# A change to a kernel

A Trainium2 kernel in Tile for eight cores. Each change is traced through the code before it is run; then its result is given, and at the end why.

## The reference

~~~python
import numpy as np
import jax
import jax.numpy as jnp
def _softmax(x, axis=-1):
    return jax.nn.softmax(x, axis=axis)
def _gelu(x):
    return jax.nn.gelu(x, approximate=True)
def _silu(x):
    return jax.nn.silu(x)
def _sigmoid(x):
    return jax.nn.sigmoid(x)
def _layernorm(x, axis=-1, eps=1e-5):
    m = jnp.mean(x, axis=axis, keepdims=True)
    v = jnp.var(x, axis=axis, keepdims=True)
    return (x - m) / jnp.sqrt(v + eps)
def _scatter_add(tgt, idx, src, axis=0):
    return tgt.at[idx].add(src)
def _segment_sum(src, seg, n):
    return jax.ops.segment_sum(src, seg, n)
kernel_name = 'mk_conv_seq_d1_conv_nhwc256_79adce'
def setup_float32(seed: int = 0):
    np.random.seed(seed)
    _w = jnp.asarray
    def _rec_inputs():
        import jax
        import jax.numpy as jnp
        _gk = jax.random.key(0)
        x = -0.0002928 + 1 * jax.random.normal(jax.random.fold_in(_gk, 1), (4, 64, 64, 256), jnp.float32)
        return x
    x = _rec_inputs()
    def _L0_conv_setup():
        import jax, jax.numpy as jnp
        import numpy as np
        key = jax.random.key(0)
        ks = jax.random.split(key, 8)
        B, W, H, C = (4, 64, 64, 256)
        C2 = C // 2
        s = 0.05
        x = jax.random.normal(ks[0], (B, W, H, C), dtype=jnp.float32)
        Wq = jax.random.normal(ks[1], (C, C2), dtype=jnp.float32) * s
        bq = jax.random.normal(ks[2], (C2,), dtype=jnp.float32) * s
        Wk = jax.random.normal(ks[3], (C, C2), dtype=jnp.float32) * s
        bk = jax.random.normal(ks[4], (C2,), dtype=jnp.float32) * s
        Wv = jax.random.normal(ks[5], (C, C), dtype=jnp.float32) * s
        bv = jax.random.normal(ks[6], (C,), dtype=jnp.float32) * s
        gamma = jnp.array([0.5], dtype=jnp.float32)
        return {'x': x, 'Wq': Wq, 'bq': bq, 'Wk': Wk, 'bk': bk, 'Wv': Wv, 'bv': bv, 'gamma': gamma}
    _L0_conv_all = _L0_conv_setup()
    _L0_conv_in = {k: v for k, v in _L0_conv_all.items() if k in ('Wq', 'bq', 'Wk', 'bk', 'Wv', 'bv', 'gamma', )}
    del _L0_conv_all
    return {
        "x": x,
        "L0_conv_Wq": _L0_conv_in["Wq"],
        "L0_conv_bq": _L0_conv_in["bq"],
        "L0_conv_Wk": _L0_conv_in["Wk"],
        "L0_conv_bk": _L0_conv_in["bk"],
        "L0_conv_Wv": _L0_conv_in["Wv"],
        "L0_conv_bv": _L0_conv_in["bv"],
        "L0_conv_gamma": _L0_conv_in["gamma"],
    }
def reference_float32(x, L0_conv_Wq, L0_conv_bq, L0_conv_Wk, L0_conv_bk, L0_conv_Wv, L0_conv_bv, L0_conv_gamma):
    import jax
    import jax.numpy as jnp
    def _L0_conv_ref(x, Wq, bq, Wk, bk, Wv, bv, gamma):
        import jax, jax.numpy as jnp
        import numpy as np
        B, W, H, C = x.shape
        N = W * H
        q = jnp.einsum('bwhc,cd->bwhd', x, Wq) + bq
        k = jnp.einsum('bwhc,cd->bwhd', x, Wk) + bk
        v = jnp.einsum('bwhc,cd->bwhd', x, Wv) + bv
        pq = q.reshape(B, -1, N)
        pk = k.reshape(B, -1, N)
        pv = v.reshape(B, -1, N)
        energy = jnp.einsum('bcn,bcm->bnm', pq, pk)
        attention = jax.nn.softmax(energy, axis=-1)
        out = jnp.einsum('bcm,bnm->bcn', pv, attention)
        out = out.reshape(B, W, H, C)
        return gamma * out + x
    def _gn(v, G=32, eps=1e-5):
        B_, H_, W_, C_ = v.shape
        g = v.reshape(B_, H_, W_, G, C_ // G)
        m = jnp.mean(g, axis=(1, 2, 4), keepdims=True)
        s = jnp.var(g, axis=(1, 2, 4), keepdims=True)
        return ((g - m) / jnp.sqrt(s + eps)).reshape(v.shape)
    def _ln_c(v, eps=1e-6):
        m = jnp.mean(v, axis=-1, keepdims=True)
        s = jnp.var(v, axis=-1, keepdims=True)
        return (v - m) / jnp.sqrt(s + eps)
    def _ln_t(v, eps=1e-5):
        m = jnp.mean(v, axis=-1, keepdims=True)
        s = jnp.var(v, axis=-1, keepdims=True)
        return (v - m) / jnp.sqrt(s + eps)
    def _to_tokens(v):
        B_, H_, W_, C_ = v.shape
        return v.reshape(B_, H_ * W_, C_)
    def _from_tokens(t, like):
        return t.reshape(like.shape)
    x = _L0_conv_ref(x, L0_conv_Wq, L0_conv_bq, L0_conv_Wk, L0_conv_bk, L0_conv_Wv, L0_conv_bv, L0_conv_gamma)
    return x
def setup_inputs():
    return {k: jnp.asarray(v).astype(jnp.bfloat16) for k, v in setup_float32(0).items()}
def reference(**inputs):
    out = reference_float32(**{k: v.astype(jnp.float32) for k, v in inputs.items()})
    return jax.tree.map(lambda v: v.astype(jnp.bfloat16), out)
~~~

## The kernel

This version passes the check below.

~~~python
from concourse import bass, masks, mybir
from concourse import replica_groups as RG
from concourse.libnrt import PhysicalAddress
F32 = mybir.dt.float32
I32 = mybir.dt.int32
BF16 = mybir.dt.bfloat16
ACTF = mybir.ActivationFunctionType
ALU = mybir.AluOpType
AX = mybir.AxisListType
ET = mybir.EngineType
CHUNKS = [(0, 512), (512, 512), (1024, 512), (1536, 256), (1792, 256)]
NP = 14
R_MAX = 2.0**80
R_MIN = 2.0**-60
def input_shard_spec():
    return {"x": (("core_a", "core_b"), None, None, None)}
def _peer(arm, r):
    base = arm.logical - arm.logical % 8
    me = RG.logical_to_physical_core_id(arm.logical, arm.node_id_4)
    to = RG.logical_to_physical_core_id(base + r, arm.node_id_4)
    pa = PhysicalAddress.from_phys(to)
    mask = RG.get_dma_mask_from_physical(me, to)
    return dict(pid=pa.pnc, routing_id=arm.pa.rid, dma_engine_mask=mask)
def _n_engines(arm, src, dst):
    base = arm.logical - arm.logical % 8
    a = RG.logical_to_physical_core_id(base + src, arm.node_id_4)
    b = RG.logical_to_physical_core_id(base + dst, arm.node_id_4)
    return bin(RG.get_dma_mask_from_physical(a, b)).count("1")
def kernel(tc, ins, outs):
    nc = tc.nc
    x, out = ins["x"], outs[0]
    xf = x[:, :, :, :].flatten()
    nch = len(CHUNKS)
    h_v = nc.vector.partition_id() % 2
    h_a = nc.scalar.partition_id() % 2
    with (
        tc.sbuf_pool(name="const", bufs=1) as cp,
        tc.sbuf_pool(name="work", bufs=1) as wp,
        tc.psum_pool(name="ps", bufs=2) as pp,
    ):
        ones = cp.tile([128, 512], BF16, name="ones")
        nc.vector.memset(ones[:], 1.0)
        one1 = cp.tile([1, 1], F32, name="one1")
        nc.vector.memset(one1[:], 1.0)
        ident = cp.tile([128, 128], BF16, name="ident")
        masks.make_identity(nc, ident[:])
        xl = cp.tile([128, 2, 8, 256], BF16, name="xl")
        xsrc = xf.rearrange("(c g k j e) -> c g k j e", c=128, g=2, k=2, j=8)
        xr = cp.tile([128, 2, 2, 1024], BF16, name="xr")
        xrsrc = xf.rearrange("(c g a k e) -> c g a k e", c=128, g=2, a=2, k=2)
        wqk = cp.tile([128, 2, 256], BF16, name="wqk")
        wv = cp.tile([128, 2, 256], BF16, name="wv")
        bqk = cp.tile([128, 256], BF16, name="bqk")
        bvt = cp.tile([128, 2], BF16, name="bvt")
        gam = cp.tile([128, 1], BF16, name="gam")
        bvf = cp.tile([128, 2], F32, name="bvf")
        gamf = cp.tile([128, 1], F32, name="gamf")
        for arm in tc.SwitchCoreId([ET.SP], n=128):
            k = arm.logical % 2
            for g in range(2):
                for q in range(2):
                    nc.sync.dma_start(
                        out=xl[:, g, 4 * q : 4 * q + 4, :], in_=xsrc[:, g, k, 4 * q : 4 * q + 4, :]
                    )
            nc.sync.dma_start(out=wv[:], in_=ins["L0_conv_Wv"][:, :].rearrange("(k p) d -> p k d", p=128))
        nc.scalar.dma_start(out=wqk[:, :, 0:128], in_=ins["L0_conv_Wq"][:, :].rearrange("(k p) d -> p k d", p=128))
        nc.scalar.dma_start(out=wqk[:, :, 128:256], in_=ins["L0_conv_Wk"][:, :].rearrange("(k p) d -> p k d", p=128))
        nc.scalar.dma_start(out=bqk[:, 128:256], in_=ins["L0_conv_bk"][:].partition_broadcast(128))
        nc.gpsimd.dma_start(out=bqk[:, 0:128], in_=ins["L0_conv_bq"][:].partition_broadcast(128))
        nc.gpsimd.dma_start(
            out=bvt[:], in_=ins["L0_conv_bv"][:].rearrange("(k p) -> p k", p=128), allow_slow_non_contiguous=True
        )
        nc.gpsimd.dma_start(out=gam[:], in_=ins["L0_conv_gamma"][:].partition_broadcast(128))
        tl = cp.tile([1, 1], F32, name="tl")
        nc.scalar.activation(out=tl[:], in_=one1[:], func=ACTF.Exp)
        xT = cp.tile([128, 2, 2, 8, 128], BF16, name="xT")
        Q = cp.tile([128, 16, 128], BF16, name="Q")
        Ks = cp.tile([128, 128], BF16, name="Ks")
        Kall = cp.tile([128, 2, 2, 8, 128], BF16, name="Kall")
        Vq = [cp.tile([128, 2, 4, 2, 256], BF16, name=f"V{q}") for q in range(2)]
        units = [(ci, 0, 2) for ci in range(nch - 1)] + [(nch - 1, 0, 1), (nch - 1, 1, 1)]
        recv = [cp.tile([128, 8, gn, CHUNKS[ci][1]], BF16, name=f"recv{i}") for i, (ci, _, gn) in enumerate(units)]
        Kt = Kall[:, :, :, :, :].rearrange("c g h j d -> c (g h j) d")
        lim = cp.tile([128, 2, nch], F32, name="lim")
        flag = cp.tile([128, 16], BF16, name="flag")
        fall = cp.tile([128, 8, 16], BF16, name="fall")
        fint = cp.tile([128, 1], I32, name="fint")
        def vt(rho):
            h, j, e = rho // 16, rho % 16 // 2, rho % 2
            return Vq[j // 4][:, h, j % 4, e, :]
        Qf = Q[:].rearrange("c j d -> c (j d)")
        ov = ovs = out[:, :, :, :].rearrange("b w h c -> b (w h c)").rearrange(
            "b (c g a k n) -> c b k g a n", c=128, g=2, a=2, k=2
        )
        with tc.collective(
            replica_groups=[list(range(8))],
            shared_outs=[Kall[:], Vq[0][:], Vq[1][:], fall[:]] + [t[:] for t in recv],
            sems=5 + len(units),
        ) as cc, tc.manual_schedule(engines={ET.PE, ET.DVE, ET.Activation}):
            def ps_e(shape, dt=F32):
                return pp.tile(shape, dt, name="e", tag="e", bufs=2)
            def ps_a(shape, dt=F32):
                return pp.tile(shape, dt, name="a", tag="a", bufs=2)
            warm = ps_a([128, 512])
            for i in range(8):
                nc.tensor.matmul(warm[:], lhsT=ones[:, 0:128], rhs=ones[:], start=True, stop=True)
            def tr(q, g):
                first = q == 0 and g == 0
                ps = (ps_e if first else ps_a)([128, 2, 4, 128], BF16)
                for k in range(2):
                    for j in range(4):
                        nc.tensor.transpose(
                            out=ps[:, k, j, :], in_=xl[:, g, 4 * q + j, k * 128 : (k + 1) * 128], identity=ident[:]
                        )
                dst = xT[:, :, g, 4 * q : 4 * q + 4, :]
                if first:
                    nc.vector.tensor_copy(out=dst, in_=ps[:])
                else:
                    nc.scalar.copy(out=dst, in_=ps[:])
            bb = bqk[:].rearrange("c (a d) -> c a d", a=2)
            def proj(ps, g, js, c0, c1):
                for i, j in enumerate(js):
                    for k in range(2):
                        nc.tensor.matmul(
                            ps[:, i, :],
                            lhsT=xT[:, k, g, j, :],
                            rhs=wqk[:, k, c0:c1],
                            start=k == 0,
                            stop=k == 1,
                        )
            def kput(ps, g, j0, nj):
                nc.vector.tensor_tensor(
                    out=Kall[:, g, bass.ds(h_v, 1), j0 : j0 + nj, :].rearrange("c o j d -> c (o j) d"),
                    in0=ps,
                    in1=bb[:, 1:2, :].to_broadcast([128, nj, 128]),
                    op=ALU.add,
                )
            def qput(ps, g, q):
                i0 = g * 8 + 4 * q
                nc.vector.tensor_tensor(
                    out=Q[:, i0 : i0 + 4, :], in0=ps, in1=bb[:, 0:1, :].to_broadcast([128, 4, 128]), op=ALU.add
                )
            def qproj(g, q):
                ps = ps_a([128, 4, 128])
                proj(ps, g, range(4 * q, 4 * q + 4), 0, 128)
                qput(ps[:], g, q)
            def vproj(jp, e, dve=False):
                ps = ps_a([128, 2, 256])
                for jj in range(2):
                    for k in range(2):
                        nc.tensor.matmul(
                            ps[:, jj, :],
                            lhsT=wv[:, k, e * 128 : (e + 1) * 128],
                            rhs=xT[:, k, :, 2 * jp + jj, :],
                            start=k == 0,
                            stop=k == 1,
                        )
                jl = 2 * jp % 4
                dst = Vq[jp // 2][:, bass.ds(h_v if dve else h_a, 1), jl : jl + 2, e, :].rearrange(
                    "p o j c -> p (o j) c"
                )
                if dve:
                    nc.vector.tensor_scalar(
                        out=dst, in0=ps[:], scalar1=bvf[:, e : e + 1], scalar2=None, op0=ALU.add
                    )
                else:
                    nc.scalar.activation(out=dst, in_=ps[:], func=ACTF.Identity, bias=bvt[:, e : e + 1])
            def send_k(g):
                for arm in tc.SwitchCoreId([ET.Pool], n=128):
                    r = arm.logical % 8
                    cc.remote_dma(Kall[:, g, r % 2], Kall[:, g, r % 2], remote_sem=cc.sems[g], **_peer(arm, r ^ 1))
                    cc.wait_inc(cc.sems[g], _n_engines(arm, r ^ 1, r), acquire=[Kall[:, g, 1 - r % 2]])
            def send_v(q):
                for arm in tc.SwitchCoreId([ET.Pool], n=128):
                    r = arm.logical % 8
                    v = Vq[q]
                    cc.remote_dma(v[:, r % 2], v[:, r % 2], remote_sem=cc.sems[2 + q], **_peer(arm, r ^ 1))
                    if q:
                        for a in range(2):
                            nc.gpsimd.dma_start(out=xr[:, :, a, :], in_=xrsrc[:, :, a, r % 2, :])
                    cc.wait_inc(cc.sems[2 + q], _n_engines(arm, r ^ 1, r), acquire=[v[:, 1 - r % 2]])
            mx = wp.tile([128, 1], BF16, name="mx")
            m1 = wp.tile([1, 1], BF16, name="m1")
            nshift = cp.tile([128, 1], F32, name="nshift")
            tr(0, 0)
            tr(1, 0)
            ps = ps_e([128, 4, 256])
            proj(ps, 0, range(4), 0, 256)
            qput(ps[:, :, 0:128], 0, 0)
            nc.vector.tensor_tensor(out=Ks[:], in0=ps[:, 0, 128:256], in1=bb[:, 1, :], op=ALU.add)
            kput(ps[:, :, 128:256], 0, 0, 4)
            tr(0, 1)
            ps = ps_e([128, 4, 128])
            proj(ps, 0, range(4, 8), 128, 256)
            kput(ps[:], 0, 4, 4)
            send_k(0)
            tr(1, 1)
            pse = ps_a([128, 512])
            nc.tensor.matmul(pse[:], lhsT=Ks[:], rhs=Qf[:, 0:512], start=True, stop=True)
            nc.vector.reduce_max(out=mx[:], in_=pse[:], axis=AX.X)
            ps = ps_e([128, 8, 128])
            proj(ps[:, 0:4, :], 1, range(4), 128, 256)
            vproj(0, 0)
            proj(ps[:, 4:8, :], 1, range(4, 8), 128, 256)
            psm = ps_a([1, 128], BF16)
            nc.tensor.transpose(out=psm[:], in_=mx[:], identity=ident[:])
            nc.vector.reduce_max(out=m1[:], in_=psm[:], axis=AX.X)
            vproj(0, 1)
            psb = ps_a([128, 1])
            nc.tensor.matmul(psb[:], lhsT=ones[0:1, 0:128], rhs=m1[:], start=True, stop=True)
            nc.vector.tensor_scalar(out=nshift[:], in0=psb[:], scalar1=-1.0, scalar2=None, op0=ALU.mult)
            kput(ps[:], 1, 0, 8)
            send_k(1)
            nc.vector.tensor_copy(out=bvf[:], in_=bvt[:])
            nc.vector.tensor_copy(out=gamf[:], in_=gam[:])
            fill = [
                lambda: vproj(1, 0),
                lambda: (vproj(1, 1, True), send_v(0)),
                lambda: vproj(2, 0, True),
                lambda: vproj(2, 1, True),
                lambda: vproj(3, 0, True),
                lambda: (vproj(3, 1, True), send_v(1)),
                lambda: qproj(0, 1),
                lambda: qproj(1, 0),
                lambda: qproj(1, 1),
            ]
            steps = []
            for ci, (n0, w) in enumerate(CHUNKS):
                T = 1024 // w
                for t in range(0, 32, T):
                    steps.append((ci, n0, w, T, t))
            P, acc, acs, pair, rinv = {}, {}, {}, {}, {}
            sfin = {}
            todo = []
            def emit_e(i):
                ci, n0, w, T, t = steps[i]
                ps = ps_e([128, T, w])
                for u in range(T):
                    nc.tensor.matmul(ps[:, u, :], lhsT=Kt[:, t + u, :], rhs=Qf[:, n0 : n0 + w], start=True, stop=True)
                p = wp.tile([128, T, w], BF16, name="p", tag="p", bufs=NP)
                nc.scalar.activation(out=p[:], in_=ps[:], func=ACTF.Exp, bias=nshift[:, 0:1], scale=1.0)
                P[i] = p
                if t // T % 2:
                    todo.append((i + (4 if i < 12 else 0), i))
            def emit_adds(i):
                ci, n0, w, T, t = steps[i]
                j = t // T
                p = P[i]
                pr = wp.tile([128, T, w], BF16, name="pr", tag="pr", bufs=2)
                nc.vector.tensor_tensor(out=pr[:], in0=P[i - 1][:], in1=p[:], op=ALU.add)
                if j == 1:
                    pair[ci] = pr
                    return
                if j == 3:
                    acs[ci] = wp.tile([128, T, w], F32, name="acs", tag="acs", bufs=2)
                src = pair[ci] if j == 3 else acs[ci]
                nc.vector.tensor_tensor(out=acs[ci][:], in0=src[:], in1=pr[:], op=ALU.add)
                if t + T == 32:
                    cur, m = acs[ci], T
                    while m > 1:
                        m //= 2
                        nxt = wp.tile([128, m, w], BF16 if m == 1 else F32, name="fold", tag=f"fold{m}", bufs=2)
                        nc.vector.tensor_tensor(out=nxt[:], in0=cur[:, 0:m, :], in1=cur[:, m : 2 * m, :], op=ALU.add)
                        cur = nxt
                    sfin[i + 4] = (ci, cur, w)
            def emit_sum(ci, sb, w):
                ps = ps_e([128, w])
                nc.tensor.matmul(ps[:], lhsT=ones[:, 0:128], rhs=sb[:, 0, :], start=True, stop=True)
                s = wp.tile([128, w], F32, name="s", tag="s", bufs=2)
                nc.scalar.copy(out=s[:], in_=ps[:])
                r = wp.tile([128, w], F32, name="rinv", tag="rinv", bufs=2)
                nc.vector.reciprocal(out=r[:], in_=s[:])
                rinv[ci] = r
                nc.vector.tensor_reduce(out=lim[:, 0, ci : ci + 1], in_=r[:], axis=AX.X, op=ALU.max)
                nc.vector.tensor_reduce(out=lim[:, 1, ci : ci + 1], in_=r[:], axis=AX.X, op=ALU.min)
                if ci == nch - 1:
                    send_flag()
            def send_flag():
                ok = wp.tile([128, 2, nch], F32, name="ok")
                nc.vector.tensor_scalar(out=ok[:, 0, :], in0=lim[:, 0, :], scalar1=R_MAX, scalar2=None, op0=ALU.is_le)
                nc.vector.tensor_scalar(out=ok[:, 1, :], in0=lim[:, 1, :], scalar1=R_MIN, scalar2=None, op0=ALU.is_ge)
                okm = wp.tile([128, 1], F32, name="okm")
                nc.vector.tensor_reduce(out=okm[:], in_=ok[:], axis=AX.XY, op=ALU.min)
                nc.vector.tensor_scalar(
                    out=flag[:], in0=okm[:].to_broadcast([128, 16]), scalar1=0.5, scalar2=None, op0=ALU.is_lt
                )
                sem = cc.sems[4 + len(units)]
                cc.remote_dma_broadcast_einops(fall[:], flag[:], remote_sem=sem, repeat="R p f -> S p R f")
                cc.wait_inc(sem, 16, acquire=[fall[:]])
            def finish_unit(ui):
                ci, g0, gn = units[ui]
                n0, w = CHUNKS[ci]
                rc = recv[ui]
                o = wp.tile([128, gn, w], F32, name="o", tag="o", bufs=2)
                nc.vector.scalar_tensor_tensor(
                    out=o[:], in0=acc[ci, g0][:, g0 : g0 + gn, 0:w], scalar=gam[:, 0:1],
                    in1=rinv[ci][:].unsqueeze(1).to_broadcast([128, gn, w]),
                    op0=ALU.mult, op1=ALU.mult,
                )
                a0, nn = n0 // 1024, n0 % 1024
                nc.vector.tensor_tensor(
                    out=rc[:, 0], in0=o[:], in1=xr[:, g0 : g0 + gn, a0, nn : nn + w], op=ALU.add
                )
                final = ui == len(units) - 1
                for arm in tc.SwitchCoreId([ET.Pool, ET.SP] + ([ET.Activation] if final else []), n=128):
                    r = arm.logical % 8
                    if r != 0:
                        cc.remote_dma(rc[:, r], rc[:, 0], remote_sem=cc.sems[4 + ui], **_peer(arm, 0))
                    else:
                        cc.wait_inc(
                            cc.sems[4 + ui],
                            sum(_n_engines(arm, s, 0) for s in range(1, 8)),
                            acquire=[rc[:, 1:8]],
                        )
                        for g in range(gn):
                            for k in range(2):
                                eng = nc.scalar if final and k else nc.sync
                                eng.dma_start(
                                    out=ov[:, :, k, g0 + g, a0, nn : nn + w],
                                    in_=rc[:, :, g, :].rearrange("c (b k) n -> c b k n", k=2)[:, :, k, :],
                                )
            def av_mm(i, g):
                ci, n0, w, T, t = steps[i]
                for u in range(T):
                    nc.tensor.matmul(
                        acc[ci, g][:, g, 0:w],
                        lhsT=vt(t + u)[:, g * 128 : (g + 1) * 128],
                        rhs=P[i][:, u, :],
                        start=(t + u == 0),
                        stop=(t + u == 31),
                    )
            av = []
            for i, (ci, n0, w, T, t) in enumerate(steps):
                if ci < nch - 1:
                    av.append((i, (0, 1), ci if t + T == 32 else None))
            last = [i for i, s in enumerate(steps) if s[0] == nch - 1]
            for g in range(2):
                for i in last:
                    av.append((i, (g,), nch - 1 + g if i == last[-1] else None))
            def emit_av(a):
                i, gs, ui = av[a]
                ci, t = steps[i][0], steps[i][4]
                if t == 0 and gs[0] == 0:
                    acc[ci, 0] = acc[ci, 1] = ps_a([128, 2, 512])
                if t == 0 and gs[0] == 1:
                    acc[ci, 1] = ps_a([128, 2, 512])
                for g in gs:
                    av_mm(i, g)
                if ui is not None:
                    finish_unit(ui)
            n = len(steps)
            a = 0
            for i in range(n):
                emit_e(i)
                if i in sfin:
                    emit_sum(*sfin.pop(i))
                if i < len(fill):
                    fill[i]()
                while todo and todo[0][0] <= i:
                    emit_adds(todo.pop(0)[1])
                lag = 5 if i < 12 else 6 if i < 22 else 7 if i < 32 else 8 if i < 42 else 9
                if i - a >= lag:
                    emit_av(a)
                    a += 1
            left = a
            while a < len(av):
                if sfin and a - left >= 5:
                    emit_sum(*sfin.pop(min(sfin)))
                emit_av(a)
                a += 1
            fm = wp.tile([128, 1], F32, name="fm")
            nc.vector.tensor_reduce(out=fm[:], in_=fall[:], axis=AX.XY, op=ALU.max)
            nc.vector.tensor_copy(out=fint[:], in_=fm[:])
        redo = nc.values_load(fint[0:1, 0:1], min_val=0, max_val=1)
        with tc.If(redo > 0):
            every = nc.dram_tensor("every", [8, 128, 2, 2048], BF16)
            so = wp.tile([128, 2, 16, 128], BF16, name="so")
            Kf = Kall[:].rearrange("c g h j d -> c (g h j d)")
            xv = xr[:].rearrange("c g a (i d) -> c g (a i) d", d=128)
            with tc.For_i(0, 16, 1) as i:
                qd = wp.tile([128, 128], BF16, name="qd")
                nc.vector.tensor_copy(out=qd[:], in_=Q[:, bass.ds(i, 1), :].rearrange("c o d -> c (o d)"))
                mxs = wp.tile([128, 4], F32, name="mxs")
                sums = wp.tile([128, 4], F32, name="sums")
                nmax = wp.tile([128, 1], F32, name="nmax")
                tot = wp.tile([128, 1], F32, name="tot")
                pn = wp.tile([128, 4, 1024], BF16, name="pn")
                def energies(k):
                    ps = pp.tile([128, 2, 512], F32, name="e", tag="e", bufs=2)
                    for u in range(2):
                        m0 = k * 1024 + u * 512
                        nc.tensor.matmul(ps[:, u, :], lhsT=qd[:], rhs=Kf[:, m0 : m0 + 512], start=True, stop=True)
                    return ps
                for k in range(4):
                    nc.vector.tensor_reduce(out=mxs[:, k : k + 1], in_=energies(k)[:], axis=AX.XY, op=ALU.max)
                nc.vector.tensor_reduce(out=tot[:], in_=mxs[:], axis=AX.X, op=ALU.max)
                nc.vector.tensor_scalar(out=nmax[:], in0=tot[:], scalar1=-1.0, scalar2=None, op0=ALU.mult)
                for k in range(4):
                    nc.scalar.activation(
                        out=pn[:, k, :], in_=energies(k)[:].rearrange("p u m -> p (u m)"), func=ACTF.Exp,
                        bias=nmax[:, 0:1], scale=1.0, accum_out=sums[:, k : k + 1],
                    )
                rs = wp.tile([128, 1], F32, name="rs")
                nc.vector.tensor_reduce(out=tot[:], in_=sums[:], axis=AX.X, op=ALU.add)
                nc.vector.reciprocal(out=rs[:], in_=tot[:])
                for k in range(4):
                    nc.vector.tensor_scalar(
                        out=pn[:, k, :], in0=pn[:, k, :], scalar1=rs[:, 0:1], scalar2=None, op0=ALU.mult
                    )
                av = pp.tile([128, 2, 512], F32, name="a", tag="a", bufs=2)
                for k in range(4):
                    tp = pp.tile([128, 8, 128], BF16, name="e", tag="e", bufs=2)
                    for u in range(8):
                        nc.tensor.transpose(out=tp[:, u, :], in_=pn[:, k, u * 128 : (u + 1) * 128], identity=ident[:])
                    pt = wp.tile([128, 8, 128], BF16, name="pt", tag="pt", bufs=2)
                    nc.scalar.copy(out=pt[:], in_=tp[:])
                    for u in range(8):
                        rho = 8 * k + u
                        for g in range(2):
                            nc.tensor.matmul(
                                av[:, g, 0:128],
                                lhsT=vt(rho)[:, g * 128 : (g + 1) * 128],
                                rhs=pt[:, u, :],
                                start=rho == 0,
                                stop=rho == 31,
                            )
                ag = wp.tile([128, 2, 128], F32, name="ag")
                nc.vector.tensor_scalar(
                    out=ag[:], in0=av[:, :, 0:128], scalar1=gamf[:, 0:1], scalar2=None, op0=ALU.mult
                )
                nc.vector.tensor_tensor(
                    out=so[:, :, bass.ds(i, 1), :].rearrange("c g o d -> c g (o d)"),
                    in0=ag[:],
                    in1=xv[:, :, bass.ds(i, 1), :].rearrange("c g o d -> c g (o d)"),
                    op=ALU.add,
                )
            sf = so[:].rearrange("c g i d -> c g (i d)")
            with tc.collective(replica_groups=[list(range(8))], shared_outs=[every[:]], sems=1) as c2:
                inc = c2.remote_dma_broadcast_einops(
                    every[:], sf, remote_sem=c2.sems[0], repeat="R c g n -> S R c g n"
                )
                print("inc", inc)
                c2.wait_inc(c2.sems[0], 16, acquire=[every[:]])
            ea = every[:].rearrange("r c g (a n) -> r c g a n", a=2)
            for r in range(8):
                for g in range(2):
                    nc.sync.dma_start(
                        out=ovs[:, r // 2, r % 2, g, :, :], in_=ea[r, :, g, :, :]
                    )
~~~

## The check

Each version is built for the chip and then run in the instruction-level simulator with its race detector on. The run must end, and the outputs must be finite and agree with the reference within bounds. A version can fail by a data race, a semaphore race, a deadlock, NaN or inf, wrong values, a read of memory that it has not written, or a refusal by the build. The simulator fills memory that was never written with NaN and refuses most reads of bytes that still belong to an earlier tile. Tile gives a tile its slot at its first write; tiles of one tag take their slots in the order in which the code first writes them, while other ready work may be reordered; a deadlock over slots is found when the kernel is built. The race detector takes semaphore waits and drains, with what follows from them, as order. Queue order serves between TensorE's matmuls and transposes, except in the row-tile case below; on another engine it does not order a compute instruction's write after an earlier compute instruction's read, whatever the distance. It also counts as data races, when nothing orders them, two engines on one PSUM bank and 32-partition quadrant, reads included; two matmuls from different row tiles of one tiling mode into one bank and quadrant; and two Pool instructions in which different Q7 cores both read or both write the same 16 partitions, the cores being counted from each operand's start partition. A wait on an engine's compute instruction covers its earlier compute instructions. Most reads of SBUF or PSUM bytes last written under another tensor's name are refused, padding included.

## Change 1, to the kernel above

~~~diff
--- before.py
+++ after.py
@@ -10,8 +10,8 @@
 ET = mybir.EngineType
 CHUNKS = [(0, 512), (512, 512), (1024, 512), (1536, 256), (1792, 256)]
 NP = 14
-R_MAX = 2.0**80
-R_MIN = 2.0**-60
+S_MIN = 2.0**-80
+S_MAX = 2.0**100
 def input_shard_spec():
     return {"x": (("core_a", "core_b"), None, None, None)}
 def _peer(arm, r):
@@ -55,6 +55,9 @@
         gam = cp.tile([128, 1], BF16, name="gam")
         bvf = cp.tile([128, 2], F32, name="bvf")
         gamf = cp.tile([128, 1], F32, name="gamf")
+        tiny = cp.tile([128, 1], F32, name="tiny")
+        nc.gpsimd.memset(tiny[:], 1e-35)
+        sh = cp.tile([128, 1], F32, name="sh")
         for arm in tc.SwitchCoreId([ET.SP], n=128):
             k = arm.logical % 2
             for g in range(2):
@@ -81,7 +84,7 @@
         units = [(ci, 0, 2) for ci in range(nch - 1)] + [(nch - 1, 0, 1), (nch - 1, 1, 1)]
         recv = [cp.tile([128, 8, gn, CHUNKS[ci][1]], BF16, name=f"recv{i}") for i, (ci, _, gn) in enumerate(units)]
         Kt = Kall[:, :, :, :, :].rearrange("c g h j d -> c (g h j) d")
-        lim = cp.tile([128, 2, nch], F32, name="lim")
+        lim = cp.tile([128, 16], F32, name="lim")
         flag = cp.tile([128, 16], BF16, name="flag")
         fall = cp.tile([128, 8, 16], BF16, name="fall")
         fint = cp.tile([128, 1], I32, name="fint")
@@ -208,7 +211,9 @@
             vproj(0, 1)
             psb = ps_a([128, 1])
             nc.tensor.matmul(psb[:], lhsT=ones[0:1, 0:128], rhs=m1[:], start=True, stop=True)
-            nc.vector.tensor_scalar(out=nshift[:], in0=psb[:], scalar1=-1.0, scalar2=None, op0=ALU.mult)
+            nc.vector.tensor_scalar(out=sh[:], in0=psb[:], scalar1=-2.0, scalar2=80.0, op0=ALU.mult, op1=ALU.add)
+            nc.vector.tensor_scalar(out=nshift[:], in0=psb[:], scalar1=-1.0, scalar2=16.0, op0=ALU.mult, op1=ALU.add)
+            nc.vector.tensor_tensor(out=nshift[:], in0=nshift[:], in1=sh[:], op=ALU.min)
             kput(ps[:], 1, 0, 8)
             send_k(1)
             nc.vector.tensor_copy(out=bvf[:], in_=bvt[:])
@@ -264,21 +269,26 @@
                         cur = nxt
                     sfin[i + 4] = (ci, cur, w)
             def emit_sum(ci, sb, w):
-                ps = ps_e([128, w])
-                nc.tensor.matmul(ps[:], lhsT=ones[:, 0:128], rhs=sb[:, 0, :], start=True, stop=True)
+                ps = ps_e([128, 2, 512])
+                nc.tensor.matmul(ps[:, 0, 0:w], lhsT=ones[:, 0:128], rhs=sb[:, 0, :], start=True, stop=True)
+                nb, b0 = w // 128, CHUNKS[ci][0] // 128
+                for b in range(nb):
+                    nc.tensor.matmul(
+                        ps[:, 1, b : b + 1], lhsT=sb[:, 0, b * 128 : (b + 1) * 128], rhs=ones[:, 0:1],
+                        start=True, stop=True,
+                    )
                 s = wp.tile([128, w], F32, name="s", tag="s", bufs=2)
-                nc.scalar.copy(out=s[:], in_=ps[:])
+                nc.scalar.activation(out=s[:], in_=ps[:, 0, 0:w], func=ACTF.Identity, bias=tiny[:, 0:1])
+                nc.scalar.copy(out=lim[:, b0 : b0 + nb], in_=ps[:, 1, 0:nb])
                 r = wp.tile([128, w], F32, name="rinv", tag="rinv", bufs=2)
                 nc.vector.reciprocal(out=r[:], in_=s[:])
                 rinv[ci] = r
-                nc.vector.tensor_reduce(out=lim[:, 0, ci : ci + 1], in_=r[:], axis=AX.X, op=ALU.max)
-                nc.vector.tensor_reduce(out=lim[:, 1, ci : ci + 1], in_=r[:], axis=AX.X, op=ALU.min)
                 if ci == nch - 1:
                     send_flag()
             def send_flag():
-                ok = wp.tile([128, 2, nch], F32, name="ok")
-                nc.vector.tensor_scalar(out=ok[:, 0, :], in0=lim[:, 0, :], scalar1=R_MAX, scalar2=None, op0=ALU.is_le)
-                nc.vector.tensor_scalar(out=ok[:, 1, :], in0=lim[:, 1, :], scalar1=R_MIN, scalar2=None, op0=ALU.is_ge)
+                ok = wp.tile([128, 2, 16], F32, name="ok")
+                nc.vector.tensor_scalar(out=ok[:, 0, :], in0=lim[:], scalar1=S_MIN, scalar2=None, op0=ALU.is_ge)
+                nc.vector.tensor_scalar(out=ok[:, 1, :], in0=lim[:], scalar1=S_MAX, scalar2=None, op0=ALU.is_le)
                 okm = wp.tile([128, 1], F32, name="okm")
                 nc.vector.tensor_reduce(out=okm[:], in_=ok[:], axis=AX.XY, op=ALU.min)
                 nc.vector.tensor_scalar(
@@ -368,9 +378,11 @@
                     emit_sum(*sfin.pop(min(sfin)))
                 emit_av(a)
                 a += 1
-            fm = wp.tile([128, 1], F32, name="fm")
+            fm = wp.tile([128, 1], BF16, name="fm")
             nc.vector.tensor_reduce(out=fm[:], in_=fall[:], axis=AX.XY, op=ALU.max)
-            nc.vector.tensor_copy(out=fint[:], in_=fm[:])
+            psf = ps_e([1, 1])
+            nc.tensor.matmul(psf[:], lhsT=fm[:], rhs=ones[:, 0:1], start=True, stop=True)
+            nc.vector.tensor_scalar(out=fint[0:1, :], in0=psf[:], scalar1=0.5, scalar2=None, op0=ALU.is_gt)
         redo = nc.values_load(fint[0:1, 0:1], min_val=0, max_val=1)
         with tc.If(redo > 0):
             every = nc.dram_tensor("every", [8, 128, 2, 2048], BF16)
@@ -436,10 +448,9 @@
                 )
             sf = so[:].rearrange("c g i d -> c g (i d)")
             with tc.collective(replica_groups=[list(range(8))], shared_outs=[every[:]], sems=1) as c2:
-                inc = c2.remote_dma_broadcast_einops(
+                c2.remote_dma_broadcast_einops(
                     every[:], sf, remote_sem=c2.sems[0], repeat="R c g n -> S R c g n"
                 )
-                print("inc", inc)
                 c2.wait_inc(c2.sems[0], 16, acquire=[every[:]])
             ea = every[:].rearrange("r c g (a n) -> r c g a n", a=2)
             for r in range(8):
~~~

### Trace

1. The diff in order.
- Constants: `R_MAX`/`R_MIN` on the reciprocal become `S_MIN`/`S_MAX` on the sum.
- New `tiny` [128,1] F32, set by a Pool memset, and new `sh` [128,1] F32.
- `lim` goes from [128,2,5] to [128,16].
- `nshift` is now made by three DVE instructions; two read `psb` (tag a) and one works in place.
- `emit_sum`: the tag e tile becomes [128,2,512]. `nb` column matmuls go into its second bank, `s` gets a bias, an ACT copy fills `lim`, and two DVE reduces go.
- `send_flag`: `ok` becomes [128,2,16] and compares sums.
- Tail: `fm` becomes BF16, a new tag e tile `psf` [1,1] takes one matmul, and DVE writes `fint[0:1, :]`.
- The redo branch drops `print` and the name `inc`.

2. Are `R_MAX` or `R_MIN` still named anywhere? Their only uses were the two `ok` lines, which now use `S_MIN` and `S_MAX`. `inc` was only printed, and the wait count was already the literal 16.

3. Who writes `tiny`? `nc.gpsimd.memset(tiny[:], 1e-35)` covers all 128 partitions of an SBUF tile, before the collective. 1e-35 lies above the smallest normal fp32, about 1.18e-38. The reader is the ACT `Identity` with `bias=tiny[:, 0:1]`, a [128,1] pointer operand. Reader and writer name the same tile, so Tile puts a semaphore between Pool and ACT. The memset depends on nothing, so no cycle can pass through it.

4. The shift. `sh` = 80 − 2m; `nshift` = 16 − m, then min(16 − m, 80 − 2m). `psb` is fp32 [128,1], fully written by the K=1 matmul. Each DVE instruction has one PSUM tensor input at most, and the `min` reads two SBUF tiles starting at partition 0. The Trainium skill ("VectorE: DVE Perf Modes") warns that same-engine read-after-write is unsafe without a semaphore. Here the dependency runs through named tiles, and `manual_schedule` fixes order without naming any semaphore, so Tile's tracking supplies the wait. In-place elementwise `tensor_tensor` has no 2-port mode and its addresses coincide exactly.

5. Does the new shift overflow? q and k entries have deviation about 0.05·16 = 0.8, so energies over 128 channels have deviation about 0.64·11.3 = 7.2. The sampled max m over 128×512 pairs is near 35. Then 16 − 35 = −19 and 80 − 70 = 10, giving −19. A global max near 50 gives exp(31), about 2^45. A row whose max is 18 gives a sum near e^-1 or more. Both lie inside 2^-80 to 2^100, and V-weighted sums stay far below fp32 max. The same shift enters numerator and denominator, so it cancels. Adding 1e-35 leaves such a sum unchanged. `redo` should be 0.

6. `emit_sum`, PSUM shape. [128,2,512] F32 is 4096 B per partition, two banks, the size tag e already has through `ps_e([128, 4, 256])`. Tags e and a take 2·2 + 2·2 = 8 banks as before. `ps[:, 0, 0:w]` lies in the first bank and `ps[:, 1, b]` in the second.

7. Column matmuls. `sb` is the last fold, where `BF16 if m == 1` holds. At w=512, T=2 the first fold has m=1; at w=256, T=4 the folds are 2, then 1. So `sb` is [128,1,w] bf16. For b=0, lhsT is [128,128] and rhs `ones[:, 0:1]` is [128,1], giving [128,1]: partition p holds the sum for column n0+b·128+p. For b=3, columns 384..511 stay within 512. Both operands are bf16.

8. Can successive `start=True` matmuls in one bank spoil earlier columns? The Trainium skill ("PSUM — Partial Sum Buffer") says the flag clears bits, not data, over the bank. Each group here is one matmul with disjoint columns and nothing accumulates later, so columns 0..nb−1 all keep their values.

9. A bank conflict? ACT may read bank 0 for `s` while PE is writing bank 1. Those are different banks. The `lim` copy reads bank 1 and depends on every column matmul, the last being b = nb−1; no PE write to that bank follows until the slot is released, which awaits both ACT reads.

10. `lim` coverage: b0 = 0, 4, 8, 12, 14 and nb = 4, 4, 4, 2, 2, so columns 0..15 are written exactly once. `send_flag` runs only for ci = 4. Is ci = 4 the last summed? `pop(min(sfin))` and the loop's `i in sfin` take keys in step order, so yes. The reads of all 16 columns therefore follow all writes in emission order and depend on them.

11. `ok`: both halves [128,16] are filled before the XY min. `okm` now differs by partition, where it once was uniform. Does a fault on partition 57 still reach partition 0? `fall` carries `flag` per partition, `fm` takes the max over cores and 16 columns, and the matmul `lhsT=fm[:]`, `rhs=ones[:, 0:1]` sums over 128 partitions. The `is_gt 0.5` turns any positive count into 1. Every core gets all eight flags, so all take the same branch.

12. Tail legality. `fm` [128,1] bf16 is a max output, exact for 0 or 1 and no accumulation. `psf` [1,1] is fp32 at partition 0. DVE reads it and writes int32 to SBUF `fint[0:1, :]`, and `values_load` reads only `fint[0:1, 0:1]`; unwritten partitions 1..127 are never read. The matmul in PE order comes after all AV matmuls, and `fm` waits only on `fall`'s acquire, which hangs on `flag` from earlier work. No loop of waits forms. The tag e slot it needs was last held by the e tiles of energies and sums, all consumed by ACT.

13. Neighbours. The removed reduces only read `r`; `r` is still released by `finish_unit`. The fold1 tile is now read by up to five matmuls instead of one, all in `emit_sum`, and fold1 has two slots. ACT gains one short copy fed by PE work queued ahead of the next energy matmul, so the PE and ACT orders agree.

14. Space. Const large tiles: 1024 + 256 + 16384 + 2048 + 512 + 8192 + 4096 + 256 + 8192 + 16384 + 65536 = 122880 B. Work: p 28672, pr 4096, acs 8192, fold2 4096, fold1 2048, s 4096, rinv 4096, o 8192 = 63488. Redo: so 8192, qd 256, pn 8192, pt 4096, ag 1024 = 21760. Together 208128. Small tiles at 32 B granularity add about 1000, of which this change brings near 128 (`tiny` 32, `sh` 32, `ok` 64; `lim` stays at 64). About 209200 against about 208 KiB leaves some 3.6 KB.

15. Weighing. No step led to a fault. The riskiest new access is the second bank of the `emit_sum` tile, written column by column and copied into `lim`. It is closed by `b0 = CHUNKS[ci][0] // 128` covering all 16 columns, and by the single-matmul groups that only clear bits. The non-uniform flag is closed by the `psf` matmul. The version should pass.

Verdict before the run: it passes the check (chance of passing: 90 in 100).

### Result

The version passed the check.

## Why change 1 passed

A near version produced NaN or inf:

~~~text
concourse.bass_interp.WorkerFailure: Worker process crashed during simulation: 1 (exit code 1), 2 (exit code 1), 5 (exit code 1), 6 (exit code 1), 7 (exit code 1), 8 (exit code 1)
Worker 1 raised bass_rust.NonfiniteError: dt.float32@e_1424_set:[[1024, 128], [1, 1024]]_acted has 131072 nonfinite elements, 100%
(The other workers' errors are in this exception's `raised`, and on stderr.)
~~~

From that version to this one (the hunks that bear on the fault; 6 others are left out):

~~~diff
--- before.py
+++ after.py
@@ -209,5 +212,7 @@
             psb = ps_a([128, 1])
             nc.tensor.matmul(psb[:], lhsT=ones[0:1, 0:128], rhs=m1[:], start=True, stop=True)
-            nc.vector.tensor_scalar(out=nshift[:], in0=psb[:], scalar1=-1.0, scalar2=200.0, op0=ALU.mult, op1=ALU.add)
+            nc.vector.tensor_scalar(out=sh[:], in0=psb[:], scalar1=-2.0, scalar2=80.0, op0=ALU.mult, op1=ALU.add)
+            nc.vector.tensor_scalar(out=nshift[:], in0=psb[:], scalar1=-1.0, scalar2=16.0, op0=ALU.mult, op1=ALU.add)
+            nc.vector.tensor_tensor(out=nshift[:], in0=nshift[:], in1=sh[:], op=ALU.min)
             kput(ps[:], 1, 0, 8)
             send_k(1)
~~~

The change could most easily have broken at the exponent's bias. Every `Exp` in `emit_e` uses `nshift`, taken from a sampled maximum m, and the result must stay inside fp32. The code now computes 16 − m and 80 − 2m and keeps the lower with `op=ALU.min`; the second is lower only above m = 64. By the reference's scales, energies deviate by about 7.2 and m is likely near 35, so `nshift` is about −19. A global maximum near 50 then gives exp(31), about 2^45. The bias cancels between numerator and sum, so the values hold.

The near version had `scalar2=200.0` in that place: exp(e − m + 200). Since fp32 exp overflows above about 88.7, every energy above m − 111 becomes infinite, which at these scales is every one. That fits the message: a tag `e` sized [128, 1024] activation result with `131072 nonfinite elements, 100%`, and 128 · 1024 = 131072. The message names no line, but in the printed code only the `Exp` in `emit_e` applies `nshift` to a tag `e` tile of 1024 elements per partition. Six other hunks between the two versions are not printed; the hunk shown is enough to make and to remove this overflow.

The deciding rule is fp32 range applied to `out = func(scale * in + bias)`, the form the Trainium skill gives for ACTIVATE. The old kernel was protected by its bias of −m. By the estimates above, this input reaches neither the redo branch nor m above 64, so the pass says little about either; no printed output shows them.

On a chip. No chip run of this version is shown, and a pass in the simulator leaves that open.

The trace in hindsight. The forecast was right. Step 5 decided it: it worked out the bias as −19 and bounded the exponent at 31, which is the risk the near version shows. Step 13 is false in "The removed reduces only read `r`": they also wrote `lim[:, 0, ci : ci + 1]` and `lim[:, 1, ci : ci + 1]`, whose replacement step 10 covers. The space sum of step 14 recounts to 208128 B, and step 10's sixteen columns recount as well. The pass settles the build's acceptance of the sum tile, `psf` and the space, and the order around them in the simulator. Step 5's m near 35 and maximum near 50 are estimates that no run printed.

To carry over. When a change moves the bias of a softmax's `Exp`, compute the largest energy plus the new bias from the input scales and compare it with fp32's limit near 88.7, then check that the smallest row sum stays inside the fallback's thresholds.
